# A change to a kernel

A Trainium2 kernel in raw Bass. Each change is traced through the code before it is run; then its result is given, and at the end why.

## The inputs

From the reference program:

~~~python
kernel_name = 'mk_vit_tower_cls_d1_tok_img256_r4_590122'
~~~

The reference program's inputs, by name, type and shape:

~~~text
x: float32 [16, 64, 56, 56]
cls_tok: float32 [1, 1, 64]
L0_tok_W1: float32 [576, 64]
L0_tok_b1: float32 [64]
L0_tok_W2: float32 [64, 576]
L0_tok_b2: float32 [576]
L0_tok_W3: float32 [576, 64]
L0_tok_b3: float32 [64]
L0_attn_w_norm1: float32 [64]
L0_attn_w_qkv: float32 [64, 192]
L0_attn_w_out: float32 [64, 64]
L0_attn_b_out: float32 [64]
L0_attn_w_norm2: float32 [64]
L0_ffn_router_w1: float32 [64, 32]
L0_ffn_router_b1: float32 [32]
L0_ffn_router_w2: float32 [32, 6]
L0_ffn_router_b2: float32 [6]
L0_ffn_expert_w1: float32 [6, 64, 64]
L0_ffn_expert_b1: float32 [6, 64]
L0_ffn_expert_w2: float32 [6, 64, 64]
L0_ffn_expert_b2: float32 [6, 64]
L0_ffn_expert_w3: float32 [6, 64, 64]
L0_ffn_expert_b3: float32 [6, 64]
~~~

## The kernel

This version passes the check below. Parts that the changes do not touch are left out, as marked.

~~~python
from contextlib import ExitStack
import numpy as np
import concourse.bass as bass
from concourse import mybir
F32 = mybir.dt.float32
F32R = mybir.dt.float32r
I32 = mybir.dt.int32
ALU = mybir.AluOpType
ACT = mybir.ActivationFunctionType
AX_X = mybir.AxisListType.X
B, C, H, W = 16, 64, 56, 56
HEADS, HD = 8, 8
E, RH = 6, 32
TOKENS = H * W + 1
P = 128
# ... lines 16 to 18 left out
N = ROWS * W
TILE, NT = 112, 4
PAIRS = B // 2
NCLS = PAIRS
UNITS = 9
XC_LEN = 9 * PW + W
XR_LEN = 7 * PW + W
EPS_LN, EPS_RMS, EPS_ATT = 1e-5, 1e-6, 1e-6
# ... lines 27 to 43 left out
def build(nc, xpad, pack, out):
    ctx = ExitStack()
    with ctx:
        def sb(name, shape, dt=F32):
            return ctx.enter_context(nc.sbuf_tensor(name, shape, dt))
        def sem(name):
            return ctx.enter_context(nc.semaphore(name))
        packed = sb("packed", [P, PACK_W])
        split_hi = sb("split_hi", [P, SPLIT_W], F32R)
        split_lo = sb("split_lo", [P, SPLIT_W], F32R)
# ... lines 54 to 60 stand in the diff
        def hi_of(name, a=0, b=None):
            lo, hi = COLS[name]
            return split_hi[:, lo + a:(hi if b is None else lo + b)]
        def lo_of(name, a=0, b=None):
            lo, hi = COLS[name]
            return split_lo[:, lo + a:(hi if b is None else lo + b)]
# ... lines 67 to 69 left out
        h1 = sb("h1", [P, N])
        h1s = [sb(f"h1s{m}", [P, N], F32R) for m in range(2)]
# ... lines 72 to 74 left out
        hn_new = sb("hn_new", [P, N])
        q_new = sb("q_new", [P, N])
# ... lines 77 to 85 stand in the diff
        ek1 = sb("ek1", [TILE, NT, P])
        k_tok = sb("k_tok", [TILE, NT, P])
        v_tok = sb("v_tok", [TILE, NT, P + 2])
        kv_sum = sb("kv_sum", [P, P + 2])
        kv_cls = sb("kv_cls", [P, P + 2])
        ring = [sb(f"ring_{n}", [P, CHUNKS * N]) for n in ("h", "hn", "q")]
        cur = [sb(f"cur_{n}", [P, N]) for n in ("h", "hn", "q")]
        cls_h = cst("cls")
        cls_hn = sb("cls_hn", [P, NCLS])
# ... lines 95 to 118 left out
        ys = [sb(f"ys{m}", [P, N], F32R) for m in range(2)]
# ... lines 120 to 122 left out
        g_logit, g_shift, g_exp, g_p, g_e1, g_o1, g_rest, g_e2, g_o2, g_a, g_b, g_sum = (
# ... lines 124 to 126 left out
        g_max, g_tot, g_inv, g_top, g_i1, g_top2, g_i2, g_dif, g_ed, g_one, g_r1, g_r2 = (
            sb(f"gs_{n}", [TILE, G])
            for n in ("max", "tot", "inv", "top", "i1", "top2", "i2", "dif", "ed", "one", "r1", "r2"))
        g_parts = sb("g_parts", [TILE, NT, 2, 2 * E], F32R)
        gates_c = sb("gates_c", [4 * E, N], F32R)
# ... lines 132 to 135 left out
        out_t = sb("out_t", [TILE, NT * P])
        ps = ctx.enter_context(nc.psum_tensor("ps", [P, 8, 512], F32))
        S0, S1, L0, L1, M0, F5, F6, F7 = range(8)
        KV = (F7, F5)
# ... lines 140 to 148 stand in the diff
                             "varb_done", "rxc_done", "router_done", "logit_done", "gt_done", "fh1_done",
                             "fgb_done", "fh2_done", "fw3_done", "outt_done"))
        (h1hi_set, th_set, h_set, sqa_set, eq_set, ek_set, v_set, attc_set, sqb_set, sqc_set, yhi_set, rh_set,
         gexp_set, ged_set, gatesc_set, f1_set, f2_set, outt_set) = (
# ... lines 153 to 161 stand in the diff
         ylo_set, gate_step, gh_set, res_set) = (
# ... lines 163 to 170 stand in the diff
            if unit == UNITS - 1:
                return xp[:, :].rearrange("p (r c) -> p r c", c=PW)[:, :, 0:W]
            m, img = unit // 2, unit % 2
            if m < 3:
                return xc[img][:, :].rearrange("p (r c) -> p r c", c=PW)[:, m:m + ROWS, 0:W]
            return xr[img][:, :].rearrange("p (r c) -> p r c", c=PW)[:, :, 0:W]
        def as_rows(ap):
            return ap.rearrange("p (r c) -> p r c", c=W)
        def bank(b, n=N, p0=0, p1=P):
            return ps[p0:p1, b, 0:n]
        def half(img):
            return slice(64 * img, 64 * img + 64)
        FULL, CLS = (NT, TILE), (1, NCLS)
# ... lines 184 to 274 left out
            sp.wait_ge(out_stored, 32 + 32 * last + 16)
# ... lines 276 to 289 stand in the diff
                else:
                    pe.wait_ge(th_set, UNITS * s + u - 1)
                b = S0 + u % 2
                if u == UNITS - 1:
# ... lines 294 to 299 left out
                mm.then_inc(s_done, 1)
            def w3(s, u):
                pe.wait_ge(gated_set, UNITS * s + u + 1)
# ... lines 303 to 315 left out
            def to_channels(b, src, geo):
                nt, tw = geo
                for k in range(nt):
                    mm = pe.transpose(bank(b)[:, k * tw:(k + 1) * tw], src[0:tw, k * P:(k + 1) * P],
                                      ident[0:tw, 0:tw])
                return mm
            def center_a(s, geo, h):
                n = geo[0] * geo[1]
                if s is not 0:
                    pe.wait_ge(h_set, s + 1)
                    pe.wait_ge(kvsum_set, s)
                pe.matmul(bank(L1, n), cst("center"), h[:, 0:n], start=True, stop=True).then_inc(ctr_done, 1)
# ... lines 328 to 341 stand in the diff
                if t is not None:
                    pe.wait_ge(y_set, t + 1)
                for k in range(nt):
                    at = 2 * P * (k % 2)
                    mm = pe.matmul(ps[0:tw, KV[k // 2], at:at + 2 * P], u_a[:, k * tw:(k + 1) * tw],
                                   wqkv_n[:, P:3 * P], start=True, stop=True)
                mm.then_inc(kv_done, 1)
            def kv_outer(s, geo):
                nt, tw = geo if geo is FULL else (1, 1)
                pe.wait_ge(kf_set, 2 * s + 2)
                pe.wait_ge(v_set, s + 1)
                pe.wait_ge(qf_set, s + 1)
# ... lines 354 to 356 left out
                mm.then_inc(kvp_done, 1)
# ... lines 358 to 373 left out
            def att_channels(t, f):
                pe.wait_ge(att_set, 2 * t + 2)
                if f is not None:
                    pe.wait_ge(outt_set, f)
                to_channels(F6, att, FULL).then_inc(attc_done, 1)
            def out_proj(t, geo):
                n = geo[0] * geo[1]
                pe.wait_ge(attc_set, t + 1)
                if geo is CLS:
                    pe.wait_ge(res_set, t - 1)
                pe.matmul(bank(M0, n), cst("wo"), att_c[:, 0:n], start=True, stop=True).then_inc(wo_done, 1)
# ... lines 385 to 387 left out
            def spread_b(t, geo):
                pe.wait_ge(rxb_set, t + 1)
                to_channels(F5, rx_b, geo).then_inc(rxb_done, 1)
# ... lines 391 to 413 left out
            def logits(t, geo):
                nt, tw = geo
                pe.wait_ge(rh_set, t + 1)
                for k in range(nt):
                    mm = pe.matmul(ps[0:tw, F7, 2 * E * k:2 * E * (k + 1)], rh[:, k * tw:(k + 1) * tw],
                                   cst("rw2")[0:2 * RH, :], start=True, stop=True)
                mm.then_inc(logit_done, 1)
            def gates_channels(t, geo):
                nt, tw = geo
                pe.wait_ge(gate_step, GATE_STEPS * (t + 1))
# ... lines 424 to 428 left out
            def expert_h1(t, geo, j):
                n = geo[0] * geo[1]
                ep, img = j // 2, j % 2
                if j > 0:
                    pe.wait_ge(f1_set, E * t + j)
                for w in (hi_of, lo_of):
                    mm = pe.matmul(bank(S0, n), w("ew1", ep * P, (ep + 1) * P), ys[img][:, 0:n],
                                   start=(w is hi_of), stop=(w is lo_of))
                mm.then_inc(fh1_done, 1)
            def expert_gate(t, geo, j):
                n = geo[0] * geo[1]
                if j > 0:
                    pe.wait_ge(gh_set, E * t + j)
                pe.matmul(bank(F6, n), hi_of("gate_sel", j * P, (j + 1) * P)[0:4 * E], gates_c[:, 0:n],
                          start=True, stop=True).then_inc(fgb_done, 1)
            def expert_h2(t, geo, j):
                n = geo[0] * geo[1]
                ep = j // 2
                pe.wait_ge(f1_set, E * t + j + 1)
                if j > 0:
                    pe.wait_ge(f2_set, E * t + j)
                pe.matmul(bank(S1, n), cst("ew2", ep * P, (ep + 1) * P), f1[j % 2][:, 0:n],
                          start=True, stop=True).then_inc(fh2_done, 1)
            def expert_bias(t, geo, tb):
# ... lines 453 to 459 stand in the diff
                n = geo[0] * geo[1]
                ep, img = j // 2, j % 2
                pe.wait_ge(gh_set, E * t + j + 1)
                pe.matmul(bank(M0, n, 64 * img, 64 * img + 64), cst("ew3", ep * C, (ep + 1) * C), gh[j % 3][:, 0:n],
                          start=False, stop=(j >= E - 2)).then_inc(fw3_done, 1)
            def out_tokens(t, geo):
                nt, tw = geo
                pe.wait_ge(res_set, t + 1)
                for k in range(nt):
                    mm = pe.transpose(ps[0:tw, F6, k * P:(k + 1) * P], res[:, k * tw:(k + 1) * tw], ident)
# ... lines 470 to 483 stand in the diff
                if b: spread_b(t, geo_t)
                if a: w2(s, 7); w2(s, 8)
                if x: gates_channels(f, geo_f)
# ... lines 487 to 507 stand in the diff
                if x: out_tokens(f, geo_f)
            pe.wait_ge(pack_loaded, 16)
            pe.wait_ge(setup_dve, SETUP_DVE)
            for s_, n_ in ((attn_done, 1), (w3_done, UNITS)):
                pe.sem_inc(s_, n_)
            prime_pe = [w1_done, wo_done, ms_done, rxb_done, ctrb_done, varb_done, rxc_done, router_done,
                        logit_done, gt_done, attc_done, outt_done]
            for s_ in prime_pe:
                pe.sem_inc(s_, 1)
            pe.sem_inc(s_done, UNITS)
            for s_ in (fh1_done, fgb_done, fh2_done, fw3_done):
# ... lines 519 to 525 stand in the diff
            with pe.Fori(0, CHUNKS) as c:
# ... lines 527 to 541 left out
            step(None, last + 1, last, CLS, FULL)
            step(None, None, last + 1, FULL, CLS)
        @block.scalar
        def _(act):
# ... lines 546 to 552 stand in the diff
                act.wait_ge(gated_set, UNITS * s + u - 2)
                act.activation(th[u % 3][:, :], bank(S0 + u % 2), ACT.Tanh, bias=b2_half[:, m:m + 1],
                               scale=0.5).then_inc(th_set, 1)
            def unfold_out(s):
                act.wait_ge(w3_done, UNITS * (s + 1))
                act.wait_ge(ring_stored, 48 * s)
# ... lines 559 to 566 stand in the diff
            def exp_q(s, geo):
                n = geo[0] * geo[1]
                act.wait_ge(q_done, s + 1)
                act.activation(eq[:, 0:n], bank(L1, n), ACT.Exp).then_inc(eq_set, 1)
            def exp_k(s, geo):
                nt, tw = geo
                act.wait_ge(kv_done, s + 1)
# ... lines 574 to 580 left out
                if nt == 1:
                    act.sem_inc(ek_set, 1)
            def att_copy(t):
                act.wait_ge(attc_done, t + 1)
                act.activation(att_c[:, :], bank(F6), ACT.Copy).then_inc(attc_set, 1)
# ... lines 586 to 599 left out
            def router_relu(t, geo):
                n = geo[0] * geo[1]
                act.wait_ge(router_done, t + 1)
                act.activation(rh[:, 0:n], ps[0:2 * RH, F7, 0:n], ACT.Relu,
                               bias=cst("rb1")[0:2 * RH]).then_inc(rh_set, 1)
# ... lines 605 to 617 left out
            def relu1(t, geo, j):
                n = geo[0] * geo[1]
                act.wait_ge(fh1_done, E * t + j + 1)
                act.wait_ge(fh2_done, E * t + j - 1)
                act.activation(f1[j % 2][:, 0:n], bank(S0, n), ACT.Relu,
                               bias=cst("eb1")[:, j // 2:j // 2 + 1]).then_inc(f1_set, 1)
            def relu2(t, geo, j):
                n = geo[0] * geo[1]
                act.wait_ge(fh2_done, E * t + j + 1)
                act.wait_ge(gh_set, E * t + j - 1)
                act.activation(f2[j % 2][:, 0:n], bank(S1, n), ACT.Relu,
                               bias=cst("eb2")[:, j // 2:j // 2 + 1]).then_inc(f2_set, 1)
            def out_copy(t, geo):
                nt, tw = geo
                act.wait_ge(outt_done, t + 1)
                act.wait_ge(out_stored, 32 * t)
# ... lines 634 to 643 stand in the diff
                    act.activation(att_c[:, 0:NCLS], cls_att[:, :], ACT.Copy).then_inc(attc_set, 1)
                if x: gate_exp(f, geo_f)
# ... lines 646 to 654 stand in the diff
                if x: relu1(f, geo_f, 0); relu1(f, geo_f, 1); relu2(f, geo_f, 0)
                if a: center_a(s, FULL)
# ... lines 657 to 667 stand in the diff
            act.activation(w3_half[:, :], cst("w3"), ACT.Copy, scale=0.5).then_inc(setup_act, 1)
# ... lines 669 to 674 stand in the diff
                act.sem_inc(s_, 1)
            act.sem_inc(yhi_set, 2)
            act.sem_inc(f1_set, E)
            act.sem_inc(f2_set, E)
# ... lines 679 to 695 left out
            step(None, last + 1, last, CLS, FULL)
            step(None, None, last + 1, FULL, CLS)
        @block.gpsimd
# ... lines 699 to 708 stand in the diff
                pool.wait_ge(h3_set, t)
                pool.tensor_tensor(sum_b[:, 0:n], h[:, 0:n], h2[:, 0:n], ALU.add).then_inc(sumb_set, 1)
            def rms_b_(t, geo):
                nt, tw = geo
                pool.wait_ge(msb_set, t + 1)
                power(rms_b, ms_b, 2 * nt, tw).then_inc(rmsb_set, 1)
            def rstd_b_(t, geo):
# ... lines 716 to 721 stand in the diff
                pool.wait_ge(sumb_set, f + 1)
                pool.wait_ge(res_set, f)
                pool.tensor_tensor(h3_ffn[:, 0:n], nrm_b[:, 0:n], sum_b[:, 0:n], ALU.add).then_inc(h3f_set, 1)
            def step(s, t, f, geo_t=FULL, geo_f=FULL, h=cur[0]):
                if f is not None:
                    keep_h3(f, geo_f)
                if t is not None:
                    if f is not None:
# ... lines 730 to 742 stand in the diff
            with pool.Fori(1, CHUNKS) as c:
# ... lines 744 to 752 left out
            step(None, last + 1, last, CLS, FULL, cls_h)
            step(None, None, last + 1, FULL, CLS)
        @block.vector
# ... lines 756 to 764 stand in the diff
                                      h1s[img][half(img), :].bitcast(F32), ALU.subtract).then_inc(h1lo_set, 1)
            def gate_pixels(s, u):
                dve.wait_ge(th_set, UNITS * s + u + 1)
                dve.wait_ge(w3_done, UNITS * s + u - 2)
                dve.scalar_tensor_tensor(as_rows(gated[u % 3][:, :]), as_rows(th[u % 3][:, :]), 1.0, x_view(u),
                                         ALU.add, ALU.mult).then_inc(gated_set, 1)
            def deviations_a(s, geo):
# ... lines 772 to 796 stand in the diff
                dve.tensor_scalar(eq1[:, 0:n], eq[:, 0:n], 1.0, None, ALU.min).then_inc(eq1_set, 1)
                dve.wait_ge(eq1_set, s + 1)
                dve.scalar_tensor_tensor(q[:, 0:n], bank(L1, n), 1.0, eq1[:, 0:n], ALU.add, ALU.max).then_inc(qf_set, 1)
            def elu_k(s, geo):
# ... lines 801 to 803 left out
                dve.tensor_scalar(ek1[0:tw, 0:nt, :], ek[0:tw, 0:nt, :], 1.0, None, ALU.min).then_inc(ek1_set, 1)
                dve.wait_ge(ek1_set, s + 1)
                for b in range((nt + 1) // 2):
                    k = min(2, nt - 2 * b)
                    src = ps[0:tw, KV[b], 0:2 * P * k].rearrange("p (k c) -> p k c", k=k)
                    dve.scalar_tensor_tensor(k_tok[0:tw, 2 * b:2 * b + k, :], src[:, :, 0:P], 1.0,
                                             ek1[0:tw, 2 * b:2 * b + k, :], ALU.add, ALU.max).then_inc(kf_set, 1)
                if nt == 1:
                    dve.sem_inc(kf_set, 1)
# ... lines 813 to 839 left out
            def attended(t):
                dve.wait_ge(attn_done, t + 1)
                wide = P + 2 * HEADS
# ... lines 843 to 867 left out
            def spread_b(t, geo):
                nt, tw = geo
                dve.wait_ge(rmsb_set, t + 1)
                spread_copy(rx_b[0:tw, 0:nt * P], rms_b[0:tw, 0:2 * nt], nt, tw, rxb_set)
            def block_out(t, geo, f):
                n = geo[0] * geo[1]
                dve.wait_ge(rxb_done, t + 1)
                if f is not None:
                    dve.wait_ge(h3f_set, f + 1)
                dve.scalar_tensor_tensor(nrm_b[:, 0:n], h2[:, 0:n], cst("norm2"), bank(F5, n), ALU.mult,
                                         ALU.mult).then_inc(nrm_set, 1)
                dve.wait_ge(nrm_set, t + 1)
                dve.wait_ge(sumb_set, t + 1)
                dve.tensor_tensor(h3[:, 0:n], nrm_b[:, 0:n], sum_b[:, 0:n], ALU.add).then_inc(h3_set, 1)
            def variance_b(t, geo):
                nt, tw = geo
                dve.wait_ge(varb_done, t + 1)
                dve.tensor_scalar(var_b[0:tw, 0:2 * nt], ps[0:tw, F5, 0:2 * nt], EPS_LN, None,
                                  ALU.add).then_inc(varb_set, 1)
            def spread_c(t, geo):
                nt, tw = geo
                dve.wait_ge(rstdb_set, t + 1)
                spread_copy(rx_c[0:tw, 0:nt * P], rstd_b[0:tw, 0:2 * nt], nt, tw, rxc_set)
            def normed_b(t, geo):
# ... lines 892 to 905 stand in the diff
                def flat(x):
                    return x[0:tw, 0:w]
                def grp(x):
                    return x[0:tw, 0:w].rearrange("p (g e) -> p g e", e=E)
                def one(x):
                    return x[0:tw, 0:g]
                def wide(x):
                    return x[0:tw, 0:g].unsqueeze(2).to_broadcast([tw, g, E])
                def after(k):
                    dve.wait_ge(gate_step, GATE_STEPS * t + k)
                if part == 0:
                    dve.wait_ge(logit_done, t + 1)
                    dve.tensor_tensor(flat(g_logit), ps[0:tw, F7, 0:w], cst("rb2")[0:tw, 0:w],
                                      ALU.add).then_inc(gate_step, 1)
                    after(1)
# ... lines 921 to 980 stand in the diff
                dve.wait_ge(fgb_done, E * t + j + 1)
                dve.wait_ge(fw3_done, E * t + j - 2)
                dve.tensor_tensor(gh[j % 3][:, 0:n], f2[j % 2][:, 0:n], bank(F6, n), ALU.mult).then_inc(gh_set, 1)
            def result(t, geo):
# ... lines 985 to 987 left out
                dve.wait_ge(h3f_set, t + 1)
# ... lines 989 to 1028 stand in the diff
            dve.tensor_copy(split_hi[:, :], packed[:, 0:SPLIT_W]).then_inc(setup_dve, 1)
            dve.wait_ge(setup_dve, 1)
            dve.tensor_tensor(split_lo[:, :], packed[:, 0:SPLIT_W], split_hi[:, :].bitcast(F32),
                              ALU.subtract).then_inc(setup_dve, 1)
            dve.tensor_scalar(wqkv_n[:, :], cst("wqkv"), cst("norm1"), None, ALU.mult).then_inc(setup_dve, 1)
            dve.memset(exponent[:, :], -0.5).then_inc(setup_dve, 1)
            dve.memset(v_tok[:, :, :], 1.0).then_inc(setup_dve, 1)
            dve.wait_ge(setup_act, 2)
            dve.sem_inc(setup_dve, 2)
            dve.sem_inc(gated_set, UNITS)
            for s_ in (den_set, den_set, zed_set, att_set, att_set, h2_set, msb_set, rxb_set, nrm_set, h3_set,
# ... lines 1040 to 1052 stand in the diff
            dve.wait_ge(kvsum_set, 1)
            dve.tensor_copy(kv_sum[:, :], kv_cls[:, :]).then_inc(setup_dve, 1)
# ... lines 1055 to 1073 left out
def kernel(**inputs):
# ... lines 1075 to 1088 left out
    w1, w2, w3 = a["L0_tok_W1"].reshape(C, 9, C), a["L0_tok_W2"].reshape(C, C, 9), a["L0_tok_W3"].reshape(C, 9, C)
# ... lines 1090 to 1101 left out
    for img in range(2):
# ... lines 1103 to 1121 left out
    for part in range(2):
        for img in range(2):
# ... lines 1124 to 1129 left out
    for img in range(2):
# ... lines 1131 to 1156 left out
~~~

## The check

Each version is built for the chip and then run in the instruction-level simulator with its race detector on. The run must end, and the outputs must be finite and agree with the reference within bounds. A version can fail by a data race, a semaphore race, a deadlock, NaN or inf, wrong values, a read of memory that it has not written, or a refusal by the build. The simulator fills memory that was never written with NaN and refuses most reads of bytes that still belong to an earlier tile.

## Change 1, to the kernel above

~~~diff
--- before.py
+++ after.py
@@ -54,7 +54,7 @@
         w3_half = sb("w3_half", [P, 4 * C + P])
         wqkv_n = sb("wqkv_n", [P, 3 * P])
         b2_half = sb("b2_half", [P, 5])
-        exponent = sb("exponent", [TILE, 4 * NT])
+        exponent = sb("exponent", [TILE, 2 * NT])
         def cst(name, a=0, b=None):
             lo, hi = COLS[name]
             return packed[:, lo + a:(hi if b is None else lo + b)]
@@ -77,9 +77,12 @@
         sq_a = sb("sq_a", [P, N])
         xc_a = sb("xc_a", [P, N])
         u_a = sb("u_a", [P, N])
-        var_a = sb("var_a", [TILE, 4 * NT])
-        rstd_a = sb("rstd_a", [TILE, 4 * NT])
-        rx_a = sb("rx_a", [TILE, 2, NT * P])
+        var_u = sb("var_u", [TILE, 2 * NT])
+        var_h = sb("var_h", [TILE, 2 * NT])
+        rstd_u = sb("rstd_u", [TILE, 2 * NT])
+        rstd_h = sb("rstd_h", [TILE, 2 * NT])
+        rx_u = sb("rx_u", [TILE, NT * P])
+        rx_h = sb("rx_h", [TILE, NT * P])
         eq = sb("eq", [P, N])
         eq1 = sb("eq1", [P, N])
         ek = sb("ek", [TILE, NT, P])
@@ -140,9 +143,10 @@
         pack_loaded, x_loaded, cur_loaded = sem("pack_loaded"), sem("x_loaded"), sem("cur_loaded")
         ring_stored, out_stored = sem("ring_stored"), sem("out_stored")
         setup_dve, setup_act = sem("setup_dve"), sem("setup_act")
-        (w1_done, s_done, w3_done, ctr_done, vara_done, rxa_done, q_done, kv_done, kvp_done, clsatt_done) = (
-            sem(n) for n in ("w1_done", "s_done", "w3_done", "ctr_done", "vara_done", "rxa_done", "q_done",
-                             "kv_done", "kvp_done", "clsatt_done"))
+        (w1_done, s_done, w3_done, ctr_done, vara_done, rxu_done, rxh_done, q_done, kv_done, kvp_done,
+         clsatt_done) = (
+            sem(n) for n in ("w1_done", "s_done", "w3_done", "ctr_done", "vara_done", "rxu_done", "rxh_done",
+                             "q_done", "kv_done", "kvp_done", "clsatt_done"))
         (attn_done, attc_done, wo_done, ms_done, rxb_done, ctrb_done, varb_done, rxc_done, router_done,
          logit_done, gt_done, fh1_done, fgb_done, fh2_done, fw3_done, outt_done) = (
             sem(n) for n in ("attn_done", "attc_done", "wo_done", "ms_done", "rxb_done", "ctrb_done",
@@ -153,9 +157,9 @@
             sem(n) for n in ("h1hi_set", "th_set", "h_set", "sqa_set", "eq_set", "ek_set", "v_set", "attc_set",
                              "sqb_set", "sqc_set", "yhi_set", "rh_set", "gexp_set", "ged_set", "gatesc_set",
                              "f1_set", "f2_set", "outt_set"))
-        (h1_set, h1lo_set, gated_set, xca_set, var_set, rxa_set, hn_set, u_set, eq1_set, qf_set, ek1_set, kf_set,
+        (h1_set, h1lo_set, gated_set, xca_set, var_set, rxu_set, rxh_set, hn_set, u_set, eq1_set, qf_set, ek1_set, kf_set,
          kvsum_set, kvm_set, clsden_set, clsatt_set) = (
-            sem(n) for n in ("h1_set", "h1lo_set", "gated_set", "xca_set", "var_set", "rxa_set", "hn_set", "u_set",
+            sem(n) for n in ("h1_set", "h1lo_set", "gated_set", "xca_set", "var_set", "rxu_set", "rxh_set", "hn_set", "u_set",
                              "eq1_set", "qf_set", "ek1_set", "kf_set", "kvsum_set", "kvm_set", "clsden_set",
                              "clsatt_set"))
         (den_set, zed_set, att_set, h2_set, msb_set, rxb_set, nrm_set, h3_set, xcb_set, varb_set, rxc_set, y_set,
@@ -163,8 +167,8 @@
             sem(n) for n in ("den_set", "zed_set", "att_set", "h2_set", "msb_set", "rxb_set", "nrm_set", "h3_set",
                              "xcb_set", "varb_set", "rxc_set", "y_set", "ylo_set", "gate_step", "gh_set",
                              "res_set"))
-        rstda_set, rmsb_set, rstdb_set, sumb_set, h3f_set = (
-            sem(n) for n in ("rstda_set", "rmsb_set", "rstdb_set", "sumb_set", "h3f_set"))
+        rstdu_set, rstdh_set, rmsb_set, rstdb_set, sumb_set, h3f_set = (
+            sem(n) for n in ("rstdu_set", "rstdh_set", "rmsb_set", "rstdb_set", "sumb_set", "h3f_set"))
         GATE_STEPS = 24
         SETUP_DVE = 7
         def x_view(unit):
@@ -276,14 +280,17 @@
         @block.tensor
         def _(pe):
             ident = cst("ident")
-            def w1(s):
-                pe.wait_ge(x_loaded, 144 * s)
-                for u in range(UNITS - 1):
+            def w1(s, part):
+                if part == 0:
+                    pe.wait_ge(x_loaded, 144 * s)
+                    pe.wait_ge(hn_set, s)
+                for u in range(4 * part, 4 * part + 4):
                     m, img = u // 2, u % 2
                     pe.matmul(as_rows(bank(L0, p0=64 * img, p1=64 * img + 64)), cst("w1", m * C, (m + 1) * C),
                               x_view(u), start=(m == 0), stop=False)
-                pe.matmul(as_rows(bank(L0)), cst("w1", 4 * C), x_view(UNITS - 1), start=False,
-                          stop=True).then_inc(w1_done, 1)
+                if part == 1:
+                    pe.matmul(as_rows(bank(L0)), cst("w1", 4 * C), x_view(UNITS - 1), start=False,
+                              stop=True).then_inc(w1_done, 1)
             def w2(s, u):
                 if u < 2:
                     pe.wait_ge(h1lo_set, 2 * s + 1 + u)
@@ -328,14 +335,16 @@
             def var_mean_a(s, geo):
                 pe.wait_ge(sqa_set, s + 1)
                 token_mean(L0, sq_a, geo, vara_done)
-            def spread_a(s, geo):
-                pe.wait_ge(rxa_set, 2 * s + 2)
-                to_channels(L1, rx_a[:, 0, :], geo)
-                to_channels(L0, rx_a[:, 1, :], geo).then_inc(rxa_done, 1)
+            def spread_u(s, geo):
+                pe.wait_ge(rxu_set, s + 1)
+                pe.wait_ge(xca_set, s + 1)
+                to_channels(L1, rx_u, geo).then_inc(rxu_done, 1)
+            def spread_hn(s, geo):
+                pe.wait_ge(rxh_set, s + 1)
+                to_channels(L0, rx_h, geo).then_inc(rxh_done, 1)
             def q_prod(s, geo):
                 n = geo[0] * geo[1]
                 pe.wait_ge(u_set, s + 1)
-                pe.wait_ge(hn_set, s + 1)
                 pe.matmul(bank(L1, n), wqkv_n[:, 0:P], u_a[:, 0:n], start=True, stop=True).then_inc(q_done, 1)
             def kv_prod(s, geo, t=None):
                 nt, tw = geo
@@ -453,7 +462,7 @@
                 n = geo[0] * geo[1]
                 pe.wait_ge(gatesc_set, t + 1)
                 if tb is not None:
-                    pe.wait_ge(sqc_set, tb + 1)
+                    pe.wait_ge(xcb_set, tb + 1)
                 pe.matmul(bank(M0, n), hi_of("eb3")[0:4 * E], gates_c[:, 0:n], start=True, stop=False)
                 pe.matmul(bank(M0, n), lo_of("eb3")[0:4 * E], gates_c[:, 0:n], start=False, stop=False)
             def expert_out(t, geo, j):
@@ -470,14 +479,15 @@
                 mm.then_inc(outt_done, 1)
             def step(s, t, f, geo_t=FULL, geo_f=FULL):
                 a, b, x = s is not None, t is not None, f is not None
-                if a: w1(s)
+                if a: w1(s, 0)
                 if b and geo_t is FULL: attention(t, s, f)
                 if x: router(f, geo_f, s)
+                if a: w1(s, 1)
+                if b and geo_t is FULL: att_channels(t, f)
+                if x: logits(f, geo_f)
                 if a: w2(s, 0); w2(s, 1)
-                if x: logits(f, geo_f)
-                if b and geo_t is FULL: att_channels(t, f)
+                if b: out_proj(t, geo_t)
                 if a: w2(s, 2); w3(s, 0); w3(s, 1)
-                if b: out_proj(t, geo_t)
                 if a: w2(s, 3); w2(s, 4); w3(s, 2); w3(s, 3)
                 if b: mean_sq_b(t, geo_t)
                 if a: w2(s, 5); w2(s, 6); w3(s, 4); w3(s, 5)
@@ -487,21 +497,24 @@
                 if a: w3(s, 6); w3(s, 7)
                 if b: center_b(t, geo_t)
                 if a: w3(s, 8)
-                if x: expert_h1(f, geo_f, 0); expert_bias(f, geo_f, t)
-                if x: expert_h1(f, geo_f, 1); expert_h2(f, geo_f, 0); expert_gate(f, geo_f, 0)
+                if x: expert_h1(f, geo_f, 0); expert_gate(f, geo_f, 0); expert_h1(f, geo_f, 1)
                 if a: center_a(s, FULL, h_new)
+                if x: expert_h2(f, geo_f, 0); expert_h1(f, geo_f, 2)
+                if a: var_mean_a(s, FULL)
                 if b: var_mean_b(t, geo_t)
-                if x: expert_h1(f, geo_f, 2); expert_h2(f, geo_f, 1)
-                if a: var_mean_a(s, FULL)
-                if x: expert_gate(f, geo_f, 1)
-                if x: expert_h1(f, geo_f, 3); expert_h2(f, geo_f, 2)
-                if x: expert_out(f, geo_f, 0); expert_out(f, geo_f, 1); expert_gate(f, geo_f, 2)
+                if x: expert_h2(f, geo_f, 1); expert_gate(f, geo_f, 1); expert_bias(f, geo_f, t)
+                if x: expert_h1(f, geo_f, 3)
+                if x: expert_out(f, geo_f, 0); expert_out(f, geo_f, 1)
+                if x: expert_h2(f, geo_f, 2); expert_gate(f, geo_f, 2)
+                if a: spread_u(s, FULL)
+                if x: expert_h1(f, geo_f, 4); expert_h2(f, geo_f, 3)
                 if b: spread_c(t, geo_t)
-                if a: spread_a(s, FULL)
-                if x: expert_h1(f, geo_f, 4); expert_h2(f, geo_f, 3); expert_gate(f, geo_f, 3)
-                if a: q_prod(s, FULL); kv_prod(s, FULL, t)
+                if x: expert_gate(f, geo_f, 3)
+                if a: q_prod(s, FULL)
                 if x: expert_h1(f, geo_f, 5); expert_h2(f, geo_f, 4)
+                if a: kv_prod(s, FULL, t)
                 if x: expert_out(f, geo_f, 2); expert_out(f, geo_f, 3); expert_gate(f, geo_f, 4)
+                if a: spread_hn(s, FULL)
                 if x: expert_h2(f, geo_f, 5); expert_gate(f, geo_f, 5)
                 if a: kv_outer(s, FULL)
                 if x: expert_out(f, geo_f, 4); expert_out(f, geo_f, 5)
@@ -519,7 +532,8 @@
                 pe.sem_inc(s_, E)
             center_a(0, CLS, cls_h)
             var_mean_a(0, CLS)
-            spread_a(0, CLS)
+            spread_u(0, CLS)
+            spread_hn(0, CLS)
             q_prod(0, CLS)
             kv_prod(0, CLS)
             kv_outer(0, CLS)
@@ -546,7 +560,11 @@
             def unfold_hidden(s):
                 act.wait_ge(w1_done, s + 1)
                 act.wait_ge(h1lo_set, 2 * s)
+                act.wait_ge(s_done, UNITS * s)
                 act.activation(h1[:, :], bank(L0), ACT.Relu, bias=cst("b1")).then_inc(h1_set, 1)
+                for img in range(2):
+                    act.activation(h1s[img][half(img), :], bank(L0, p0=64 * img, p1=64 * img + 64), ACT.Relu,
+                                   bias=cst("b1")[half(img)]).then_inc(h1hi_set, 1)
             def gate_tanh(s, u):
                 m = u // 2
                 act.wait_ge(s_done, UNITS * s + u + 1)
@@ -559,8 +577,8 @@
                 act.activation(h_new[:, :], bank(L0), ACT.Identity, bias=cst("b3")).then_inc(h_set, 1)
             def center_square(b, x, sq, geo, copied, squared):
                 n = geo[0] * geo[1]
+                act.activation(sq[:, 0:n], bank(b, n), ACT.Square).then_inc(squared, 1)
                 act.activation(x[:, 0:n], bank(b, n), ACT.Copy).then_inc(copied, 1)
-                act.activation(sq[:, 0:n], bank(b, n), ACT.Square).then_inc(squared, 1)
             def center_a(s, geo):
                 act.wait_ge(ctr_done, s + 1)
                 center_square(L1, xc_a, sq_a, geo, xca_set, sqa_set)
@@ -634,10 +652,10 @@
                 act.activation(out_t[0:tw, 0:nt * P], ps[0:tw, F6, 0:nt * P], ACT.Copy).then_inc(outt_set, 1)
             def step(s, t, f, geo_t=FULL, geo_f=FULL):
                 a, b, x = s is not None, t is not None, f is not None
+                if x: router_relu(f, geo_f)
+                if b and geo_t is FULL: att_copy(t)
                 if a: unfold_hidden(s)
-                if x: router_relu(f, geo_f)
                 if a: gate_tanh(s, 0); gate_tanh(s, 1)
-                if b and geo_t is FULL: att_copy(t)
                 if b and geo_t is CLS:
                     act.wait_ge(clsatt_set, PAIRS)
                     act.wait_ge(wo_done, t)
@@ -646,9 +664,9 @@
                 if a: gate_tanh(s, 2)
                 if b: square_b(t, geo_t)
                 if a: gate_tanh(s, 3); gate_tanh(s, 4); gate_tanh(s, 5)
+                if a: gate_tanh(s, 6)
                 if x: gate_exp_top(f, geo_f)
-                if a: gate_tanh(s, 6); gate_tanh(s, 7)
-                if a: gate_tanh(s, 8)
+                if a: gate_tanh(s, 7); gate_tanh(s, 8)
                 if x: gates_copy(f, geo_f)
                 if b: center_b(t, geo_t)
                 if a: unfold_out(s)
@@ -657,11 +675,12 @@
                 if x: relu1(f, geo_f, 2); relu2(f, geo_f, 1)
                 if x: relu1(f, geo_f, 3); relu2(f, geo_f, 2)
                 if x: relu1(f, geo_f, 4); relu2(f, geo_f, 3)
+                if x: relu1(f, geo_f, 5)
                 if a: exp_q(s, FULL)
-                if x: relu1(f, geo_f, 5)
+                if x: relu2(f, geo_f, 4)
                 if a: exp_k(s, FULL)
-                if x: relu2(f, geo_f, 4); relu2(f, geo_f, 5)
                 if b: y_hi(t, geo_t, f)
+                if x: relu2(f, geo_f, 5)
                 if x: out_copy(f, geo_f)
             act.wait_ge(pack_loaded, 16)
             act.activation(b2_half[:, :], cst("b2"), ACT.Copy, scale=0.5).then_inc(setup_act, 1)
@@ -669,6 +688,7 @@
             act.wait_ge(setup_act, 2)
             act.sem_inc(th_set, UNITS)
             act.sem_inc(h1_set, 1)
+            act.sem_inc(h1hi_set, 2)
             act.sem_inc(xcb_set, 1)
             act.sem_inc(h_set, 1)
             for s_ in (attc_set, sqb_set, sqc_set, rh_set, gexp_set, ged_set, gatesc_set, outt_set):
@@ -699,10 +719,14 @@
         def _(pool):
             def power(dst, src, n, tw):
                 return pool.tensor_tensor(dst[0:tw, 0:n], src[0:tw, 0:n], exponent[0:tw, 0:n], ALU.pow)
-            def rstd_a_(s, geo):
+            def rstd_u_(s, geo):
+                nt, tw = geo
+                pool.wait_ge(var_set, 2 * s + 1)
+                power(rstd_u, var_u, 2 * nt, tw).then_inc(rstdu_set, 1)
+            def rstd_h_(s, geo):
                 nt, tw = geo
                 pool.wait_ge(var_set, 2 * s + 2)
-                power(rstd_a, var_a, 4 * nt, tw).then_inc(rstda_set, 1)
+                power(rstd_h, var_h, 2 * nt, tw).then_inc(rstdh_set, 1)
             def sum_b_(t, geo, h):
                 n = geo[0] * geo[1]
                 pool.wait_ge(h2_set, t + 1)
@@ -716,6 +740,17 @@
                 nt, tw = geo
                 pool.wait_ge(varb_set, t + 1)
                 power(rstd_b, var_b, 2 * nt, tw).then_inc(rstdb_set, 1)
+            def y_lo(t, s, geo):
+                n = geo[0] * geo[1]
+                pool.wait_ge(rstdb_set, t + 1)
+                if s is not None:
+                    pool.wait_ge(rstdh_set, s + 1)
+                pool.wait_ge(y_set, t + 1)
+                for img in range(2):
+                    pool.wait_ge(yhi_set, 2 * t + 1 + img)
+                    pool.tensor_tensor(ys[img][half(1 - img), 0:n], y[half(img), 0:n],
+                                       ys[img][half(img), 0:n].bitcast(F32), ALU.subtract).then_inc(ylo_set, 1)
+                    pool.wait_ge(ylo_set, 2 * t + 1 + img)
             def keep_h3(f, geo):
                 n = geo[0] * geo[1]
                 pool.wait_ge(nrm_set, f + 1)
@@ -730,13 +765,20 @@
                         pool.wait_ge(h3f_set, f + 1)
                     sum_b_(t, geo_t, h)
                     rms_b_(t, geo_t)
+                if s is not None:
+                    rstd_u_(s, FULL)
+                if t is not None:
                     rstd_b_(t, geo_t)
                 if s is not None:
-                    rstd_a_(s, FULL)
+                    rstd_h_(s, FULL)
+                if t is not None:
+                    y_lo(t, s, geo_t)
             pool.wait_ge(setup_dve, SETUP_DVE)
             for s_ in (sumb_set, rmsb_set, rstdb_set, h3f_set):
                 pool.sem_inc(s_, 1)
-            rstd_a_(0, CLS)
+            pool.sem_inc(ylo_set, 2)
+            rstd_u_(0, CLS)
+            rstd_h_(0, CLS)
             with pool.Fori(0, CHUNKS) as c:
                 step(c + 1, None, None)
             step(CHUNKS + 1, 1, None)
@@ -756,9 +798,6 @@
         def _(dve):
             def unfold_hidden(s):
                 dve.wait_ge(h1_set, s + 1)
-                dve.wait_ge(s_done, UNITS * s)
-                for img in range(2):
-                    dve.tensor_copy(h1s[img][half(img), :], h1[half(img), :]).then_inc(h1hi_set, 1)
                 for img in range(2):
                     dve.wait_ge(h1hi_set, 2 * s + 1 + img)
                     dve.tensor_tensor(h1s[img][half(1 - img), :], h1[half(img), :],
@@ -772,25 +811,31 @@
                 nt, tw = geo
                 n = 2 * nt
                 dve.wait_ge(vara_done, s + 1)
-                dve.tensor_scalar(var_a[0:tw, 0:n], ps[0:tw, L0, 0:n], EPS_LN, None, ALU.add).then_inc(var_set, 1)
-                dve.tensor_scalar(var_a[0:tw, n:2 * n], ps[0:tw, L0, 0:n], 1.0 + EPS_RMS, EPS_LN * EPS_RMS,
+                dve.tensor_scalar(var_u[0:tw, 0:n], ps[0:tw, L0, 0:n], 1.0 + EPS_RMS, EPS_LN * EPS_RMS,
                                   ALU.mult, ALU.add).then_inc(var_set, 1)
+                dve.tensor_scalar(var_h[0:tw, 0:n], ps[0:tw, L0, 0:n], EPS_LN, None, ALU.add).then_inc(var_set, 1)
             def spread_copy(dst, src, nt, tw, done):
                 return dve.tensor_copy(dst.rearrange("p (g c) -> p g c", c=C),
                                        src.unsqueeze(2).to_broadcast([tw, 2 * nt, C])).then_inc(done, 1)
-            def spread_a(s, geo):
-                nt, tw = geo
-                dve.wait_ge(rstda_set, s + 1)
-                for k in range(2):
-                    spread_copy(rx_a[0:tw, k, 0:nt * P], rstd_a[0:tw, 2 * nt * k:2 * nt * (k + 1)], nt, tw, rxa_set)
-            def normed_a(s, geo, hn):
-                n = geo[0] * geo[1]
-                dve.wait_ge(rxa_done, s + 1)
+            def spread_u(s, geo):
+                nt, tw = geo
+                dve.wait_ge(rstdu_set, s + 1)
+                spread_copy(rx_u[0:tw, 0:nt * P], rstd_u[0:tw, 0:2 * nt], nt, tw, rxu_set)
+            def spread_hn(s, geo):
+                nt, tw = geo
+                dve.wait_ge(rstdh_set, s + 1)
+                spread_copy(rx_h[0:tw, 0:nt * P], rstd_h[0:tw, 0:2 * nt], nt, tw, rxh_set)
+            def normed_u(s, geo):
+                n = geo[0] * geo[1]
+                dve.wait_ge(rxu_done, s + 1)
                 dve.wait_ge(xca_set, s + 1)
+                dve.tensor_tensor(u_a[:, 0:n], xc_a[:, 0:n], bank(L1, n), ALU.mult).then_inc(u_set, 1)
+            def normed_hn(s, geo, hn):
+                n = geo[0] * geo[1]
+                dve.wait_ge(rxh_done, s + 1)
                 if s is not 0:
                     dve.wait_ge(ring_stored, 48 * s)
-                dve.tensor_tensor(hn[:, 0:n], xc_a[:, 0:n], bank(L1, n), ALU.mult).then_inc(hn_set, 1)
-                dve.tensor_tensor(u_a[:, 0:n], xc_a[:, 0:n], bank(L0, n), ALU.mult).then_inc(u_set, 1)
+                dve.tensor_tensor(hn[:, 0:n], xc_a[:, 0:n], bank(L0, n), ALU.mult).then_inc(hn_set, 1)
             def elu_q(s, geo, q):
                 n = geo[0] * geo[1]
                 dve.wait_ge(eq_set, s + 1)
@@ -892,14 +937,8 @@
                 n = geo[0] * geo[1]
                 dve.wait_ge(rxc_done, t + 1)
                 dve.wait_ge(xcb_set, t + 1)
+                dve.wait_ge(ylo_set, 2 * t)
                 dve.tensor_tensor(y[:, 0:n], xc_b[:, 0:n], bank(F5, n), ALU.mult).then_inc(y_set, 1)
-            def normed_b_lo(t, geo):
-                n = geo[0] * geo[1]
-                dve.wait_ge(y_set, t + 1)
-                for img in range(2):
-                    dve.wait_ge(yhi_set, 2 * t + 1 + img)
-                    dve.tensor_tensor(ys[img][half(1 - img), 0:n], y[half(img), 0:n],
-                                      ys[img][half(img), 0:n].bitcast(F32), ALU.subtract).then_inc(ylo_set, 1)
             def gates_part(t, geo, part):
                 nt, tw = geo
                 g, w = 2 * nt, 2 * nt * E
@@ -921,60 +960,63 @@
                     dve.tensor_reduce(one(g_max), grp(g_logit), AX_X, ALU.max).then_inc(gate_step, 1)
                     after(2)
                     dve.tensor_tensor(grp(g_shift), grp(g_logit), wide(g_max), ALU.subtract).then_inc(gate_step, 1)
-                    return
                 if part == 1:
                     dve.wait_ge(gexp_set, t + 1)
                     dve.tensor_reduce(one(g_tot), grp(g_exp), AX_X, ALU.add).then_inc(gate_step, 1)
                     after(4)
                     dve.reciprocal(one(g_inv), one(g_tot)).then_inc(gate_step, 1)
+                if part == 2:
                     after(5)
                     dve.tensor_tensor(grp(g_p), grp(g_exp), wide(g_inv), ALU.mult).then_inc(gate_step, 1)
                     after(6)
                     dve.tensor_reduce(one(g_top), grp(g_p), AX_X, ALU.max).then_inc(gate_step, 1)
-                    return
-                if part == 2:
+                if part == 3:
                     after(7)
                     dve.tensor_tensor(grp(g_e1), grp(g_p), wide(g_top), ALU.is_equal).then_inc(gate_step, 1)
                     after(8)
                     dve.tensor_tensor(flat(g_w1), flat(g_e1), cst("order")[0:tw, 0:w], ALU.mult).then_inc(gate_step, 1)
+                if part == 4:
                     after(9)
                     dve.tensor_reduce(one(g_i1), grp(g_w1), AX_X, ALU.max).then_inc(gate_step, 1)
                     after(10)
                     dve.tensor_tensor(grp(g_o1), grp(g_w1), wide(g_i1), ALU.is_equal).then_inc(gate_step, 1)
+                if part == 5:
                     after(11)
                     dve.scalar_tensor_tensor(flat(g_rest), flat(g_o1), -4.0, flat(g_p), ALU.mult,
                                              ALU.add).then_inc(gate_step, 1)
-                    return
-                if part == 3:
                     after(12)
                     dve.tensor_reduce(one(g_top2), grp(g_rest), AX_X, ALU.max).then_inc(gate_step, 1)
+                if part == 6:
                     after(13)
                     dve.tensor_tensor(grp(g_e2), grp(g_rest), wide(g_top2), ALU.is_equal).then_inc(gate_step, 1)
                     dve.tensor_tensor(one(g_dif), one(g_top2), one(g_top), ALU.subtract).then_inc(gate_step, 1)
                     after(14)
                     dve.tensor_tensor(flat(g_w2), flat(g_e2), cst("order")[0:tw, 0:w], ALU.mult).then_inc(gate_step, 1)
+                if part == 7:
                     after(16)
                     dve.tensor_reduce(one(g_i2), grp(g_w2), AX_X, ALU.max).then_inc(gate_step, 1)
                     after(17)
                     dve.tensor_tensor(grp(g_o2), grp(g_w2), wide(g_i2), ALU.is_equal).then_inc(gate_step, 1)
-                    return
-                dve.wait_ge(ged_set, t + 1)
-                dve.tensor_scalar(one(g_one), one(g_ed), 1.0, None, ALU.add).then_inc(gate_step, 1)
-                after(19)
-                dve.reciprocal(one(g_r1), one(g_one)).then_inc(gate_step, 1)
-                after(20)
-                dve.tensor_tensor(one(g_r2), one(g_r1), one(g_ed), ALU.mult)
-                dve.tensor_tensor(grp(g_a), grp(g_o1), wide(g_r1), ALU.mult).then_inc(gate_step, 1)
-                after(21)
-                dve.tensor_tensor(grp(g_b), grp(g_o2), wide(g_r2), ALU.mult).then_inc(gate_step, 1)
-                after(22)
-                dve.tensor_tensor(flat(g_sum), flat(g_a), flat(g_b), ALU.add)
-                by_tile = g_sum[0:tw, 0:w].rearrange("p (n e) -> p n e", n=nt)
-                dve.tensor_tensor(g_parts[0:tw, 0:nt, 0, :], g_a[0:tw, 0:w].rearrange("p (n e) -> p n e", n=nt),
-                                  g_b[0:tw, 0:w].rearrange("p (n e) -> p n e", n=nt), ALU.add).then_inc(gate_step, 1)
-                after(23)
-                dve.tensor_tensor(g_parts[0:tw, 0:nt, 1, :], by_tile, g_parts[0:tw, 0:nt, 0, :].bitcast(F32),
-                                  ALU.subtract).then_inc(gate_step, 1)
+                if part == 8:
+                    dve.wait_ge(ged_set, t + 1)
+                    dve.tensor_scalar(one(g_one), one(g_ed), 1.0, None, ALU.add).then_inc(gate_step, 1)
+                    after(19)
+                    dve.reciprocal(one(g_r1), one(g_one)).then_inc(gate_step, 1)
+                if part == 9:
+                    after(20)
+                    dve.tensor_tensor(one(g_r2), one(g_r1), one(g_ed), ALU.mult)
+                    dve.tensor_tensor(grp(g_a), grp(g_o1), wide(g_r1), ALU.mult).then_inc(gate_step, 1)
+                    after(21)
+                    dve.tensor_tensor(grp(g_b), grp(g_o2), wide(g_r2), ALU.mult).then_inc(gate_step, 1)
+                if part == 10:
+                    after(22)
+                    dve.tensor_tensor(flat(g_sum), flat(g_a), flat(g_b), ALU.add)
+                    by_tile = g_sum[0:tw, 0:w].rearrange("p (n e) -> p n e", n=nt)
+                    dve.tensor_tensor(g_parts[0:tw, 0:nt, 0, :], g_a[0:tw, 0:w].rearrange("p (n e) -> p n e", n=nt),
+                                      g_b[0:tw, 0:w].rearrange("p (n e) -> p n e", n=nt), ALU.add).then_inc(gate_step, 1)
+                    after(23)
+                    dve.tensor_tensor(g_parts[0:tw, 0:nt, 1, :], by_tile, g_parts[0:tw, 0:nt, 0, :].bitcast(F32),
+                                      ALU.subtract).then_inc(gate_step, 1)
             def gate_hidden(t, geo, j):
                 n = geo[0] * geo[1]
                 dve.wait_ge(f2_set, E * t + j + 1)
@@ -989,40 +1031,48 @@
                 dve.tensor_tensor(res[:, 0:n], h3_ffn[:, 0:n], bank(M0, n), ALU.add).then_inc(res_set, 1)
             def step(s, t, f, geo_t=FULL, geo_f=FULL, hn=cur[1]):
                 a, b, x = s is not None, t is not None, f is not None
+                if b and geo_t is FULL: attended(t)
                 if a: unfold_hidden(s)
-                if b and geo_t is FULL: attended(t)
+                if x: gates_part(f, geo_f, 0)
                 if a: gate_pixels(s, 0)
-                if x: gates_part(f, geo_f, 0)
+                if x: gates_part(f, geo_f, 1)
                 if a: gate_pixels(s, 1)
-                if x: gates_part(f, geo_f, 1)
-                if a: gate_pixels(s, 2)
                 if b: residual(t, geo_t, hn)
                 if x: gates_part(f, geo_f, 2)
+                if a: gate_pixels(s, 2)
+                if x: gates_part(f, geo_f, 3)
                 if a: gate_pixels(s, 3)
+                if x: gates_part(f, geo_f, 4)
                 if b: mean_sq_b(t, geo_t)
-                if x: gates_part(f, geo_f, 3)
-                if a: gate_pixels(s, 4); gate_pixels(s, 5)
-                if x: gates_part(f, geo_f, 4)
+                if a: gate_pixels(s, 4)
+                if x: gates_part(f, geo_f, 5)
+                if a: gate_pixels(s, 5)
+                if x: gates_part(f, geo_f, 6)
+                if x: gates_part(f, geo_f, 7)
+                if b: spread_b(t, geo_t)
                 if a: gate_pixels(s, 6)
-                if b: spread_b(t, geo_t)
+                if x: gates_part(f, geo_f, 8)
                 if a: gate_pixels(s, 7)
+                if x: gates_part(f, geo_f, 9)
                 if b: block_out(t, geo_t, f)
+                if x: gates_part(f, geo_f, 10)
                 if a: gate_pixels(s, 8)
+                if a: deviations_a(s, FULL)
                 if b: variance_b(t, geo_t)
                 if x: gate_hidden(f, geo_f, 0)
-                if a: deviations_a(s, FULL)
                 if x: gate_hidden(f, geo_f, 1)
+                if a: spread_u(s, FULL)
+                if x: gate_hidden(f, geo_f, 2)
                 if b: spread_c(t, geo_t)
-                if x: gate_hidden(f, geo_f, 2)
-                if a: spread_a(s, FULL)
+                if a: normed_u(s, FULL)
+                if x: gate_hidden(f, geo_f, 3)
                 if b: normed_b(t, geo_t)
-                if x: gate_hidden(f, geo_f, 3)
-                if a: normed_a(s, FULL, hn_new)
+                if a: spread_hn(s, FULL)
                 if x: gate_hidden(f, geo_f, 4)
                 if a: elu_q(s, FULL, q_new)
+                if a: normed_hn(s, FULL, hn_new)
                 if a: elu_k(s, FULL)
                 if x: gate_hidden(f, geo_f, 5)
-                if b: normed_b_lo(t, geo_t)
                 if a: sum_kv(s)
                 if x: result(f, geo_f)
             dve.wait_ge(pack_loaded, 16)
@@ -1040,13 +1090,13 @@
                        varb_set, rxc_set, y_set, res_set):
                 dve.sem_inc(s_, 1)
             dve.sem_inc(h1lo_set, 2)
-            dve.sem_inc(h1hi_set, 2)
-            dve.sem_inc(ylo_set, 2)
             dve.sem_inc(gate_step, GATE_STEPS)
             dve.sem_inc(gh_set, E)
             deviations_a(0, CLS)
-            spread_a(0, CLS)
-            normed_a(0, CLS, cls_hn)
+            spread_u(0, CLS)
+            normed_u(0, CLS)
+            spread_hn(0, CLS)
+            normed_hn(0, CLS, cls_hn)
             elu_q(0, CLS, cls_q)
             elu_k(0, CLS)
             sum_kv(0)
~~~

### Trace

1. Hunks in diff order.
- `exponent` shrinks to `2 * NT`. `var_a`, `rstd_a`, `rx_a` split into `_u` and `_h` tensors.
- Semaphores: `rxa_*` becomes `rxu_*` and `rxh_*`; `rstda_set` becomes `rstdu_set` and `rstdh_set`.
- PE `w1` is cut into two parts and gains `hn_set`. `spread_a` becomes `spread_u` (L1) and `spread_hn` (L0). `q_prod` loses `hn_set`.
- `expert_bias` waits `xcb_set` in place of `sqc_set`.
- PE step is reordered, with `expert_gate(f, geo_f, 0)` moved ahead of `expert_bias`.
- ACT writes the high half of `h1s` itself and gains the `s_done` wait; `center_square` swaps its two reads; its step is reordered and `h1hi_set` is primed there.
- Pool gets `rstd_u_`, `rstd_h_`, `y_lo` and the `ylo_set` priming.
- DVE loses the `h1s` copies and `normed_b_lo`, splits spread/normed, divides the gate parts into 11, and is reordered.

2. Does `exponent` still cover each power? The calls use `2 * nt`, at most 8, and the tile has 8 columns. Its memset still counts once in `setup_dve`, before Pool's wait for `SETUP_DVE`. Closed.

3. Prologue with s=0, CLS. DVE `deviations_a` raises `var_set` to 1 and 2, writing `var_u` and then `var_h`. Pool waits for 1 and then 2, in matching order. DVE `spread_u` reaches `rxu_set` 1; PE also needs `xca_set` 1 before overwriting L1. `normed_u` gives `u_set` 1. PE `spread_hn` waits `rxh_set` 1, which DVE raises after `normed_u`; no cycle. L0 is overwritten only after `var_set` 2, through `rstdh_set`, so the variance read is finished.

4. Does `q_prod` without `hn_set` overwrite something unread? It writes L1, whose reader is `normed_u`, covered by `u_set`. The hn factor is now in L0, next written by `w1(s+1, 0)`, which waits `hn_set, s+1`. For `w1(1, 0)` that needs 1, given by `normed_hn(0)`. Closed for L0 and L1.

5. `unfold_hidden` on ACT. For s=1 it waits `s_done` 9 (primed 9) and `h1lo_set` 2 (primed 2), so earlier readers of `h1s` are done. Two further reads of L0 now follow `h1_set`. Can `w3(s, 0)` overwrite L0 under them? PE issues `w2(s, 1)` first, waiting `h1lo_set` 2s+2. The DVE subtraction that raises it waits `h1hi_set` 2s+2, incremented by the second ACT read. Closed. The subtraction's inputs `h1` and `h1s` start on the same half.

6. `center_square` order. `sqc_set` no longer covers the copy, but `xcb_set` now belongs to the later instruction; ScalarE's queue is described by the Trainium skill's PSUM page as strict FIFO. `expert_bias` waits `xcb_set, tb + 1`, and `spread_u` waits `xca_set`, so the last reader is the one awaited in both places.

7. Pool `y_lo`. For t=1, `ylo_set` is primed 2, and image 0 raises it to 3 = 2t+1, image 1 to 4. DVE `normed_b(t)` waits `ylo_set` 2t before rewriting `y`. Operands are SBUF, legal for GpSimd, and `y` is guarded by `y_set`.

8. Is there a cycle in the steady step? DVE `spread_u` follows `gate_hidden` 0 and 1; PE issues h2 and gate for 0 and 1 before its `spread_u`. DVE `spread_c` follows `gate_hidden` 2; PE gate 2 is ahead of `spread_u`. DVE `normed_b` follows `gate_hidden` 3; PE gate 3 precedes `kv_prod`, which waits `y_set`. DVE `gate_hidden` 4 needs `relu2` 4, which ACT runs before `exp_k`. `normed_hn` needs PE `spread_hn`, after gate 4, which needs only `gh_set` of expert 3. Part 8 waits `ged_set`, raised after tanh 6, which needs pixels up to 3. No cycle appears.

9. Now `gates_c`. ACT `gates_copy` writes it and raises `gatesc_set`, with its body left out; PE `gates_channels` feeds it through `gt_done`. Readers on PE are `expert_bias`, with `pe.wait_ge(gatesc_set, t + 1)`, and `expert_gate`, whose body is printed whole: `if j > 0: pe.wait_ge(gh_set, E * t + j)`, then a matmul reading `gates_c[:, 0:n]`. For j=0 it has no wait at all.
In the kernel above the change, `expert_bias(f, geo_f, t)` is issued before `expert_gate(f, geo_f, 0)`, so its wait holds the PE queue for both. After the change the line is `expert_h1(f, geo_f, 0); expert_gate(f, geo_f, 0); expert_h1(f, geo_f, 1)`, and the bias comes only after `expert_gate(f, geo_f, 1)`.

10. Does some earlier PE wait imply the copy? First trip with x: f=1, t=2, s=CHUNKS+2. `gates_channels` waits `gate_step` 48, which only fixes the copy's source. `w3(s, 8)` waits `gated_set` 9s+9; that rests on tanh 8. On ACT the order is `gate_tanh(s, 7); gate_tanh(s, 8)`, then `gates_copy`, so tanh 8 says nothing of the later copy. `expert_h1(f, geo_f, 0)` skips its `f1_set` wait because j=0. The body of PE `center_b` is left out, but it serves chunk t and takes no gate data. `expert_h1(f, geo_f, 1)`, whose `f1_set` wait would follow the copy on ACT, comes after the read.

11. The tail removes the doubt over `center_b` and `w3`. In `step(None, None, last + 1, FULL, CLS)` both a and b are false. After `gates_channels`, PE goes directly to `expert_h1(…, 0)` and `expert_gate(…, 0)`, neither with a wait. `gates_copy` must wait for `gates_channels` to complete, so the selector matmul has no edge after the write to `gates_c`. Stale or partly new gates can be read. If the gate transposes use F6, that bank would conflict too, but their lines are left out.

12. The reverse direction, the next write of `gates_c` against old readers, is remote: `expert_gate(f, geo_f, 5)` leads to `gh_set`, `res_set` and the next step. It adds nothing to the finding.

13. Ranking: the prologue and the a-only loop trace clean, and no cycle was found. The first fault expected is at the first step with x, f=1: ACT's write of `gates_c` against PE's read in `expert_gate` j=0, unordered on every schedule. Wrong gate values would be the consequence, but with the race detector on, the report should be a data race on SBUF.

Verdict before the run: it fails with a data race (chance of passing: 4 in 100).

### Result

The version failed with a data race.

~~~text
RaceCondition: Single-core race (core 0)
WRITE(gates_c) without proper synchronization with prior op READ(gates_c) which is PE instruction #586, but this WRITE is only synchronized with PE instructions through #579.
Prior Instruction I-1202 :  PE Matmult out=[dt.float32@ps_set+3072:[[4096, 128], [1, 448]]] in=[dt.float32r@gates_c_set:[[448, 24], [1, 448]], dt.float32r@split_hi_set+1408:[[2304, 24], [1, 128]]] start_tensor_calc=True stop_tensor_calc=True tile_size=(32, 128) tile_position=(0, 0)  update:S[fgb_done]++1
Current Instruction I-2218 : ACT Activation wait:S[gt_done]>=R[Activation_tmp_2134] out=[dt.float32r@gates_c_set:[[448, 24], [1, 448]]] in=[dt.float32@ps_set+3584:[[4096, 24], [1, 448]], 0, 1, 0] func=ActivationFunctionType.Copy  update:S[gatesc_set]++1
~~~

## Trying a fix

Step 9 found this fault. PE #586 is the READ of `gates_c` into `F6` (`ps` offset 3072), updating `fgb_done`. ACT's Copy, the WRITE, waits only on `gt_done`, hence PE through #579. `expert_gate` at j=0 needs its own `gatesc_set` wait.

~~~diff
--- before.py
+++ after.py
@@ -449,4 +449,6 @@
                 if j > 0:
                     pe.wait_ge(gh_set, E * t + j)
+                else:
+                    pe.wait_ge(gatesc_set, t + 1)
                 pe.matmul(bank(F6, n), hi_of("gate_sel", j * P, (j + 1) * P)[0:4 * E], gates_c[:, 0:n],
                           start=True, stop=True).then_inc(fgb_done, 1)
~~~

The new wait puts the j=0 selector matmul after `gates_copy`, and its count `t + 1` is the one `expert_bias` already uses. PE has issued `gates_channels` and `w2(s, 8)` before it, so ACT can reach the copy and no cycle appears. Earlier ACT reads of `F6` are covered too. No SBUF is added. The remaining risk is a second race hidden by this one, chiefly in the reordered `y_lo`, `y_hi` or bank reuse in left-out lines. Chance of passing: 77 in 100.

The patched version passed the check.

The run confirms that the j=0 wait orders the read after the copy, and that no second fault shows in the simulator; the patched version was not run on a chip. The patch cures the fault and keeps every reordering. Nor does it hold back `expert_h1(f, geo_f, 1)` further: that call already waits for an `f1_set` count that `relu1(f, geo_f, 0)` raises on ACT, after `gates_copy`. No other printed place needs mending. The same wait in `expert_bias` is now redundant but harmless.

## Why change 1 failed

The rule comes from the code: a matmul that reads `gates_c` must be ordered after the copy that fills it, by a wait in its own body or earlier on the PE queue, either for the copy itself or for something that completes after it. In the passing kernel `expert_bias` was issued before `expert_gate(f, geo_f, 0)`, so its wait protected both.

A chip is exposed too: the Trainium skill's architecture page calls unsynchronized access from two engines a real hazard, and stale or mixed gates could be used.

The trace in hindsight. The forecast was right. Step 9 decided it by comparing the issue order of `expert_bias` and `expert_gate(f, geo_f, 0)`; steps 10 and 11 ruled out an implied order.

Step 11 left open whether the gate transposes use F6. The message shows ACT reading ps+3584 = 7·512, bank F7, so that doubt falls away. Step 9 rested on the left-out body of `gates_copy`, and step 10 on that of `center_b`. The message shows ACT waiting on `gt_done`, and its PE order ending before the read. The passing run of the patched version finds no fault in the rest of the reordering, in the simulator only.

To carry over. When calls on one engine are reordered, list each wait that an earlier call performed for a later one. Then check that each moved call is still ordered after other engines' writes of what it reads and after their earlier accesses of what it writes, by its own wait or by one that implies it. A first-iteration branch without a wait, like j=0 here, is a place to look first.
